# A change to a kernel

A Trainium2 kernel in Tile for eight cores. Each change is traced through the code before it is run; then its result is given, and at the end why.

## The inputs

From the reference program:

~~~python
kernel_name = 'mk_xattn_seq_d2_seqx_r2_630cf9'
~~~

The reference program's inputs, by name, type and shape, before any split over the cores:

~~~text
x: bfloat16 [32, 224, 512]
ctx_512: bfloat16 [32, 750, 256]
L0_xattn_Wq: bfloat16 [512, 512]
L0_xattn_bq: bfloat16 [512]
L0_xattn_Wk: bfloat16 [256, 512]
L0_xattn_bk: bfloat16 [512]
L0_xattn_Wv: bfloat16 [256, 512]
L0_xattn_bv: bfloat16 [512]
L0_xattn_gamma: bfloat16 [512]
L0_xattn_beta: bfloat16 [512]
L1_xattn_Wq: bfloat16 [512, 512]
L1_xattn_bq: bfloat16 [512]
L1_xattn_Wk: bfloat16 [256, 512]
L1_xattn_bk: bfloat16 [512]
L1_xattn_Wv: bfloat16 [256, 512]
L1_xattn_bv: bfloat16 [512]
L1_xattn_gamma: bfloat16 [512]
L1_xattn_beta: bfloat16 [512]
~~~

## The kernel

This version passes the check below.

~~~python
import math
import concourse.bass as bass
from concourse import mybir
from concourse.libnrt import (
    PhysicalAddress,
    get_dma_mask_from_physical,
    logical_to_physical_core_id,
)
from concourse.masks import make_identity
AF = mybir.ActivationFunctionType
ALU = mybir.AluOpType
BF = mybir.dt.bfloat16
F32 = mybir.dt.float32
PSUM = bass.MemoryType.PSUM
NB = 4
T = 224
TH = 112
M = 750
MP = 125
NJ = 6
E = 512
L = 256
SCALE = 1.0 / math.sqrt(E)
EPS = 1e-6
def input_shard_spec():
    b = (("core_a", "core_b", "hbm"), None, None)
    return {"x": b, "ctx_512": b}
def kernel(tc, ins, outs):
    nc = tc.nc
    out = outs[0]
    nc.scalar.preload_act_table_set("natural_log_exp_and_others")
    with (
        tc.tile_pool(name="const", bufs=1) as cp,
        tc.tile_pool(name="work", bufs=2) as wp,
        tc.tile_pool(name="ps", bufs=1, space=PSUM) as pp,
    ):
        wq, wk, wv, bkc, gb, bb = {}, {}, {}, {}, {}, {}
        W = {(l, n): ins[f"L{l}_xattn_{n}"][:] for l in (0, 1) for n in ("Wq", "Wk", "Wv", "bk", "bv", "gamma", "beta")}
        for l in (0, 1):
            wq[l] = cp.tile([128, 4, E], BF, name=f"wq{l}")
            wk[l] = cp.tile([128, 2, E], BF, name=f"wk{l}")
            wv[l] = cp.tile([128, 2, E], BF, name=f"wv{l}")
            bkc[l] = cp.tile([128, 4], BF, name=f"bkc{l}")
            gb[l] = cp.tile([TH, E], BF, name=f"gb{l}")
            bb[l] = cp.tile([TH, E], BF, name=f"bb{l}")
        gcol = cp.tile([128, 4], BF, name="gcol")
        xn = cp.tile([113, 2 * NB, E], BF, name="xn")
        yn = cp.tile([113, 2 * NB, E], BF, name="yn")
        cn = cp.tile([MP, NB, NJ, L], BF, name="cn")
        def load_w(l):
            nc.sync.dma_start(out=wk[l][:], in_=W[l, "Wk"].rearrange("(k p) e -> p k e", p=128))
            nc.sync.dma_start(out=bkc[l][:], in_=W[l, "bk"].rearrange("(k p) -> p k", p=128))
            nc.sync.dma_start(out=wq[l][:], in_=W[l, "Wq"].rearrange("(k p) e -> p k e", p=128))
        def load_b(b):
            nc.sync.dma_start(out=xn[0:TH, 2 * b:2 * b + 2, :], in_=ins["x"][b].rearrange("(h p) e -> p h e", p=TH))
            nc.sync.dma_start(out=cn[:, b], in_=ins["ctx_512"][b].rearrange("(j p) l -> p j l", p=MP))
        with tc.manual_schedule(engines={mybir.EngineType.PE, mybir.EngineType.Activation, mybir.EngineType.DVE}):
            wz = cp.tile([128, 512], BF, name="wz")
            nc.vector.memset(wz[:], 0.0)
            wps = pp.tile([128, 512], F32, name="tr", bufs=1)
            for _ in range(9):
                nc.tensor.matmul(wps[:], wz[:, 0:128], wz[:], start=True, stop=True)
            load_w(0)
            load_b(0)
            load_b(1)
            nc.sync.dma_start(out=wv[0][:], in_=W[0, "Wv"].rearrange("(k p) e -> p k e", p=128))
            nc.gpsimd.dma_start(out=xn[TH:113, :, :], in_=W[0, "bv"].unsqueeze(0).unsqueeze(0).to_broadcast([1, 2 * NB, E]))
            nc.gpsimd.dma_start(out=yn[TH:113, :, :], in_=W[1, "bv"].unsqueeze(0).unsqueeze(0).to_broadcast([1, 2 * NB, E]))
            nc.gpsimd.dma_start(out=gcol[:], in_=W[0, "gamma"].rearrange("(k p) -> p k", p=128))
            load_b(2)
            load_b(3)
            load_w(1)
            for l in (0, 1):
                if l == 1:
                    nc.sync.dma_start(out=wv[1][:], in_=W[1, "Wv"].rearrange("(k p) e -> p k e", p=128))
                nc.sync.dma_start(out=gb[l][:], in_=W[l, "gamma"].unsqueeze(0).to_broadcast([TH, E]))
                nc.sync.dma_start(out=bb[l][:], in_=W[l, "beta"].unsqueeze(0).to_broadcast([TH, E]))
            idn = cp.tile([128, 128], BF, name="idn")
            make_identity(nc, idn[:])
            ipat = cp.tile([113, 2, TH], BF, name="ipat")
            for h in range(2):
                nc.vector.tensor_copy(ipat[:, h, :], idn[0:113, 0:TH])
            ipat_fix = ipat
            epsc = cp.tile([128, 1], F32, name="epsc")
            nc.vector.memset(epsc[:], EPS)
            rz = [cp.tile([MP, NJ, 113], BF, name=f"rz{i}") for i in range(2)]
            for t in rz:
                nc.vector.memset(t[:], 0.0)
            ctxT = cp.tile([128, NB, 2, NJ, 128], BF, name="ctxT")
            xT = [cp.tile([128, 4, NB * T], BF, name=f"xT{l}") for l in (0, 1)]
            def tpose(dst, src, on_act):
                if on_act:
                    nc.scalar.activation(dst, src, AF.Copy)
                else:
                    nc.vector.tensor_copy(dst, src)
            A = [cp.tile([128, 4, L], BF, name=f"A{l}") for l in (0, 1)]
            arep = [cp.tile([128, 4, 128], BF, name=f"arep{l}") for l in (0, 1)]
            wT = {}
            def w_tk(l):
                wqT = wp.tile([128, 4, 4, 128], BF, name="wqT")
                wkT = wp.tile([128, 4, L + 1], BF, name="wkT")
                wT[l] = (wqT, wkT)
                tk = pp.tile([128, 4, L], BF, name="tr", bufs=1)
                for ft in range(4):
                    for lt in range(2):
                        nc.tensor.transpose(tk[:, ft, lt * 128:lt * 128 + 128], wk[l][:, lt, ft * 128:ft * 128 + 128], idn[:])
                nc.vector.tensor_copy(wkT[:, 0:2, 0:L], tk[:, 0:2, :])
                nc.scalar.activation(wkT[:, 2:4, 0:L], tk[:, 2:4, :], AF.Copy)
                nc.vector.tensor_copy(wkT[:, :, L], bkc[l][:])
            def w_tq(l, q):
                wqT = wT[l][0]
                tq = pp.tile([128, 2, 4, 128], BF, name="pr", bufs=2)
                for i in range(2):
                    for ft in range(4):
                        et = 2 * q + i
                        nc.tensor.transpose(tq[:, i, ft, :], wq[l][:, et, ft * 128:ft * 128 + 128], idn[:])
                nc.vector.tensor_copy(wqT[:, 2 * q], tq[:, 0])
                nc.scalar.activation(wqT[:, 2 * q + 1], tq[:, 1], AF.Copy)
            def w_a(l, et):
                wqT, wkT = wT[l]
                if l == 0:
                    ap = pp.tile([128, 512], F32, name="qk", bufs=1) if et % 2 == 0 else pp.tile([128, 512], F32, name="pc", bufs=1)
                else:
                    ap = pp.tile([128, 512], F32, name="tr", bufs=1)
                for ft in range(4):
                    nc.tensor.matmul(ap[:, 0:L + 1], wqT[:, et, ft, :], wkT[:, ft, :], start=(ft == 0), stop=(ft == 3))
                if l == 0:
                    nc.scalar.activation(A[l][:, et, :], ap[:, 0:L], AF.Copy)
                    nc.vector.tensor_copy(arep[l][:, et, :], ap[:, L:L + 1].to_broadcast([128, 128]))
                else:
                    nc.vector.tensor_scalar(A[l][:, et, :], ap[:, 0:L], gcol[:, et:et + 1], None, op0=ALU.mult)
                    nc.vector.tensor_scalar(arep[l][:, et, :], ap[:, L:L + 1].to_broadcast([128, 128]),
                                            gcol[:, et:et + 1], None, op0=ALU.mult)
            def prep_x(b):
                t = pp.tile([128, 4, 2, TH], BF, name="tr", bufs=1)
                for h in range(2):
                    for et in range(4):
                        nc.tensor.transpose(t[:, et, h, :], xn[0:TH, 2 * b + h, et * 128:et * 128 + 128], idn[0:TH, 0:TH])
                nc.vector.tensor_copy(xT[0][:, :, b * T:b * T + T], t[:].rearrange("p e h t -> p e (h t)"))
            def prep_c(b, lt, on_act):
                t = pp.tile([128, 8, 128], BF, name="pr", bufs=2)
                for j in range(NJ):
                    nc.tensor.transpose(t[:, j, 0:MP], cn[:, b, j, lt * 128:lt * 128 + 128], idn[0:MP, 0:MP])
                tpose(ctxT[:, b, lt, :, 0:MP], t[:, 0:NJ, 0:MP], on_act)
            class Step:
                def __init__(self, l, b):
                    self.l, self.b = l, b
                def q(self):
                    l, b = self.l, self.b
                    qk = pp.tile([128, 2, T], F32, name="qk", bufs=1)
                    for lt in range(2):
                        for et in range(4):
                            nc.tensor.matmul(qk[:, lt, :], A[l][:, et, lt * 128:lt * 128 + 128],
                                             xT[l][:, et, b * T:b * T + T], start=(et == 0), stop=(et == 3))
                    sp = pp.tile([128, 512], F32, name="sp", bufs=1)
                    for et in range(4):
                        nc.tensor.matmul(sp[:, 0:T], arep[l][:, et, :], xT[l][:, et, b * T:b * T + T],
                                         start=(et == 0), stop=(et == 3))
                    self.qkT = wp.tile([128, 2, T], BF, name="qkT")
                    nc.scalar.activation(self.qkT[:], qk[:], AF.Copy)
                    self.sb = wp.tile([128, T], F32, name="sb")
                    nc.scalar.activation(self.sb[:], sp[:, 0:T], AF.Copy)
                    self.lo = wp.tile([MP, NJ, T], F32, name="lo")
                    self.nm = wp.tile([MP, NJ], F32, name="nm")
                    self.zs = wp.tile([MP, NJ], F32, name="zs")
                    self.P = wp.tile([MP, NJ, T], BF, name="P")
                    self.lg = {}
                def logits(self, jp):
                    lg = self.lg[jp] = pp.tile([MP, 2, 256], F32, name="lg", bufs=2)
                    for i in range(2):
                        j = 2 * jp + i
                        for lt in range(2):
                            nc.tensor.matmul(lg[:, i, 0:T], ctxT[:, self.b, lt, j, 0:MP], self.qkT[:, lt, :],
                                             start=(lt == 0), stop=(lt == 1))
                def ttr(self, j):
                    nc.vector.tensor_tensor_reduce(self.lo[:, j, :], self.lg[j // 2][:, j % 2, 0:T], self.sb[0:MP, :],
                                                   -SCALE, 3.0e38, op0=ALU.add, op1=ALU.min,
                                                   accum_out=self.nm[:, j:j + 1])
                def ex(self, j):
                    nc.scalar.activation(self.P[:, j, :], self.lo[:, j, :], AF.Exp, bias=self.nm[:, j:j + 1], scale=-1.0,
                                         accum_out=self.zs[:, j:j + 1])
                def rc(self):
                    self.r = wp.tile([MP, NJ], F32, name="r")
                    nc.vector.reciprocal(self.r[:], self.zs[:])
                    self.rz = rz[self.b % 2]
                    nc.vector.tensor_copy(self.rz[:, :, TH], self.r[:])
                    self.cs_t = wp.tile([MP, NJ, L], BF, name="cs")
                def cs(self, j):
                    nc.vector.tensor_scalar(self.cs_t[:, j, :], cn[:, self.b, j, :], self.r[:, j:j + 1], None, op0=ALU.mult)
                def p1(self):
                    p1 = pp.tile([128, 512], F32, name="sp", bufs=1)
                    for j in range(NJ):
                        nc.tensor.matmul(p1[0:113, 0:T], self.rz[:, j, :], self.P[:, j, :],
                                         start=(j == 0), stop=(j == NJ - 1))
                    self.lm = wp.tile([113, 2, TH], BF, name="lm")
                    nc.vector.tensor_tensor(self.lm[:], p1[0:113, 0:T].rearrange("p (h t) -> p h t", h=2), ipat[:],
                                            op=ALU.add)
                def pc(self, lt):
                    if lt == 0:
                        self.pc_t = pp.tile([128, 2, T], F32, name="pc", bufs=1)
                    for j in range(NJ):
                        nc.tensor.matmul(self.pc_t[:, lt, :], self.cs_t[:, j, lt * 128:lt * 128 + 128], self.P[:, j, :],
                                         start=(j == 0), stop=(j == NJ - 1))
                def pcev(self):
                    self.pcT = wp.tile([128, 2, T], BF, name="pcT")
                    nc.scalar.activation(self.pcT[:], self.pc_t[:], AF.Copy)
                def pr(self, h):
                    l, b = self.l, self.b
                    res = xn if l == 0 else yn
                    if h == 0:
                        self.st = wp.tile([TH, 2, 6], F32, name="st")
                        self.mv = wp.tile([TH, 2, 2], F32, name="mv")
                        self.rs_t = wp.tile([TH, 2], F32, name="rs")
                        self.nmr = wp.tile([TH, 2], F32, name="nmr")
                        self.n = wp.tile([TH, 2, E], BF, name="n")
                        self.prs = {}
                    pr = self.prs[h] = pp.tile([TH, E], F32, name="pr", bufs=2)
                    nc.tensor.matmul(pr[:], self.lm[:, h, :], res[:, 2 * b + h, :], start=True, stop=False)
                    for lt in range(2):
                        nc.tensor.matmul(pr[:], self.pcT[:, lt, h * TH:h * TH + TH], wv[l][:, lt, :],
                                         start=False, stop=(lt == 1))
                def bn(self, h):
                    nc.vector.bn_stats(self.st[:, h, :], self.prs[h][:])
                    nc.vector.bn_aggr(self.mv[:, h, :], self.st[:, h, :])
                def rs(self, h0=0, h1=2):
                    rs, mv = self.rs_t[:, h0:h1], self.mv[:, h0:h1]
                    nc.scalar.activation(rs, mv[:, :, 1], AF.Ln, bias=epsc[0:TH, :])
                    nc.scalar.activation(rs, rs, AF.Exp, scale=-0.5)
                    nc.vector.scalar_tensor_tensor(self.nmr[:, h0:h1], mv[:, :, 0], -1.0, rs, op0=ALU.mult, op1=ALU.mult)
                def norm(self, h):
                    nc.scalar.activation(self.n[:, h, :], self.prs[h][:], AF.Identity, bias=self.nmr[:, h:h + 1],
                                         scale=self.rs_t[:, h:h + 1])
                def ntr(self):
                    t = pp.tile([128, 4, 2, TH], BF, name="tr", bufs=1)
                    for h in range(2):
                        for et in range(4):
                            nc.tensor.transpose(t[:, et, h, :], self.n[:, h, et * 128:et * 128 + 128], idn[0:TH, 0:TH])
                    nc.vector.tensor_copy(xT[1][:, :, self.b * T:self.b * T + T], t[:].rearrange("p e h t -> p e (h t)"))
                def affine(self, h, eng):
                    g = wp.tile([TH, E], BF, name="g")
                    eng.tensor_tensor(g[:], self.n[:, h, :], gb[self.l][:], op=ALU.mult)
                    if self.l == 0:
                        dst = yn[0:TH, 2 * self.b + h, :]
                    else:
                        p = [p for p in pieces[self.b] if p[0] <= h < p[1]][0]
                        dst = fin[self.b, p][:, h - p[0], :]
                    eng.tensor_tensor(dst, g[:], bb[self.l][:], op=ALU.add)
            pieces = {b: [(0, 2)] for b in range(NB)}
            pieces[NB - 1] = [(0, 1), (1, 2)]
            recv = {(b, p): cp.tile([TH, 8, p[1] - p[0], E], BF, name=f"recv{b}_{p[0]}") for b in range(NB) for p in pieces[b]}
            keys = list(recv)
            fin = {(b, p): cp.tile([TH, p[1] - p[0], E], BF, name=f"fin{b}_{p[0]}") for b, p in keys}
            def send(cc, b, pc):
                key = (b, pc)
                h0, h1 = pc
                rv, sem = recv[key], cc.sems[keys.index(key)]
                for arm in tc.SwitchCoreId([mybir.EngineType.Pool, mybir.EngineType.SP], n=128):
                    me = arm.logical % 8
                    base = arm.logical - me
                    root = logical_to_physical_core_id(base, arm.node_id_4)
                    if me:
                        pa = PhysicalAddress.from_phys(root, node_id=arm.node_id_4)
                        cc.remote_dma(rv[:, me], fin[key][:], remote_sem=sem, pid=pa.pnc,
                                      routing_id=pa.rid,
                                      dma_engine_mask=get_dma_mask_from_physical(arm.pa.phys, root))
                    else:
                        if key == keys[0]:
                            cc.wait_entry_barrier(synchronizes=[t[:] for t in recv.values()])
                        n_inc = 0
                        for k in range(1, 8):
                            src = logical_to_physical_core_id(base + k, arm.node_id_4)
                            n_inc += bin(get_dma_mask_from_physical(src, root)).count("1")
                        ov = out[:].rearrange("(r b) (h p) e -> p r b h e", b=NB, p=TH)
                        nc.sync.dma_start(out=ov[:, 0, b, h0:h1], in_=fin[key][:])
                        cc.wait_inc(sem, n_inc, acquire=[rv[:]])
                        for h in range(h0, h1):
                            nc.sync.dma_start(out=ov[:, 1:8, b, h], in_=rv[:, 1:8, h - h0])
            S = [Step(0, b) for b in range(NB)] + [Step(1, b) for b in range(NB)]
            w_tk(0)
            w_tq(0, 0)
            w_tq(0, 1)
            prep_x(0)
            for et in range(4):
                w_a(0, et)
            prep_c(0, 0, False)
            prep_c(0, 1, True)
            S[0].q()
            prep_x(1)
            prep_c(1, 0, False)
            prep_c(1, 1, True)
            with tc.collective(replica_groups=[list(range(8))], shared_outs=[t[:] for t in recv.values()],
                               sems=len(keys)) as cc:
                for i in range(-1, 8):
                    nx = S[i + 1] if i + 1 < 8 else None
                    cu = S[i] if i >= 0 else None
                    pv = S[i - 1] if i >= 1 else None
                    qq = S[i + 2] if i + 2 < 8 else None
                    if nx:
                        nx.logits(0)
                        nx.logits(1)
                        nx.ttr(0)
                        nx.ex(0)
                    if pv:
                        pv.rs()
                    if nx:
                        nx.ttr(1)
                        nx.ex(1)
                    if cu:
                        cu.p1()
                    if pv:
                        pv.norm(0)
                    if nx:
                        nx.ttr(2)
                        nx.ex(2)
                    if cu:
                        cu.pc(0)
                    if pv:
                        pv.norm(1)
                    if nx:
                        nx.logits(2)
                        nx.ttr(3)
                        nx.ex(3)
                        nx.ttr(4)
                        nx.ttr(5)
                    if cu:
                        cu.pc(1)
                        cu.pcev()
                    if nx:
                        nx.ex(4)
                        nx.ex(5)
                    if pv:
                        if pv.l == 0:
                            pv.ntr()
                            pv.affine(0, nc.gpsimd)
                            pv.affine(1, nc.gpsimd)
                        else:
                            pv.affine(0, nc.gpsimd)
                            pv.affine(1, nc.vector)
                            for p in pieces[pv.b]:
                                send(cc, pv.b, p)
                    if i == -1:
                        prep_x(2)
                        prep_c(2, 0, False)
                        prep_c(2, 1, True)
                    if i == 0:
                        prep_x(3)
                        prep_c(3, 0, False)
                        prep_c(3, 1, True)
                    if i == 1:
                        w_tk(1)
                        w_tq(1, 0)
                        w_tq(1, 1)
                        for et in range(4):
                            w_a(1, et)
                    if qq:
                        qq.q()
                    if nx:
                        nx.rc()
                        for j in range(3):
                            nx.cs(j)
                    if cu:
                        cu.pr(0)
                        cu.bn(0)
                        cu.pr(1)
                    if nx:
                        for j in range(3, 6):
                            nx.cs(j)
                    if cu:
                        cu.bn(1)
                la = S[7]
                for h, p in enumerate(pieces[NB - 1]):
                    la.rs(h, h + 1)
                    la.norm(h)
                    la.affine(h, nc.vector)
                    send(cc, NB - 1, p)
~~~

## The check

Each version is built for the chip and then run in the instruction-level simulator with its race detector on. The run must end, and the outputs must be finite and agree with the reference within bounds. A version can fail by a data race, a semaphore race, a deadlock, NaN or inf, wrong values, a read of memory that it has not written, or a refusal by the build. The simulator fills memory that was never written with NaN and refuses most reads of bytes that still belong to an earlier tile. Tile gives a tile its slot at its first write; tiles of one tag take their slots in the order in which the code first writes them, while other ready work may be reordered; a deadlock over slots is found when the kernel is built.

## Change 1, to the kernel above

~~~diff
--- before.py
+++ after.py
@@ -54,7 +54,7 @@
         def load_b(b):
             nc.sync.dma_start(out=xn[0:TH, 2 * b:2 * b + 2, :], in_=ins["x"][b].rearrange("(h p) e -> p h e", p=TH))
             nc.sync.dma_start(out=cn[:, b], in_=ins["ctx_512"][b].rearrange("(j p) l -> p j l", p=MP))
-        with tc.manual_schedule(engines={mybir.EngineType.PE, mybir.EngineType.Activation, mybir.EngineType.DVE}):
+        with tc.manual_schedule(engines={mybir.EngineType.PE, mybir.EngineType.Activation, mybir.EngineType.DVE, mybir.EngineType.Pool}):
             wz = cp.tile([128, 512], BF, name="wz")
             nc.vector.memset(wz[:], 0.0)
             wps = pp.tile([128, 512], F32, name="tr", bufs=1)
@@ -68,8 +68,8 @@
             nc.gpsimd.dma_start(out=yn[TH:113, :, :], in_=W[1, "bv"].unsqueeze(0).unsqueeze(0).to_broadcast([1, 2 * NB, E]))
             nc.gpsimd.dma_start(out=gcol[:], in_=W[0, "gamma"].rearrange("(k p) -> p k", p=128))
             load_b(2)
+            load_w(1)
             load_b(3)
-            load_w(1)
             for l in (0, 1):
                 if l == 1:
                     nc.sync.dma_start(out=wv[1][:], in_=W[1, "Wv"].rearrange("(k p) e -> p k e", p=128))
@@ -81,8 +81,8 @@
             for h in range(2):
                 nc.vector.tensor_copy(ipat[:, h, :], idn[0:113, 0:TH])
             ipat_fix = ipat
-            epsc = cp.tile([128, 1], F32, name="epsc")
-            nc.vector.memset(epsc[:], EPS)
+            halfc = cp.tile([128, 1], F32, name="halfc")
+            nc.vector.memset(halfc[:], -0.5)
             rz = [cp.tile([MP, NJ, 113], BF, name=f"rz{i}") for i in range(2)]
             for t in rz:
                 nc.vector.memset(t[:], 0.0)
@@ -96,6 +96,8 @@
             A = [cp.tile([128, 4, L], BF, name=f"A{l}") for l in (0, 1)]
             arep = [cp.tile([128, 4, 128], BF, name=f"arep{l}") for l in (0, 1)]
             wT = {}
+            gcolf = cp.tile([128, 4], F32, name="gcolf")
+            banks = {"lg": 2, "qk": 1, "sp": 1, "pc": 1, "pr": 2, "tr": 1}
             def w_tk(l):
                 wqT = wp.tile([128, 4, 4, 128], BF, name="wqT")
                 wkT = wp.tile([128, 4, L + 1], BF, name="wkT")
@@ -104,44 +106,49 @@
                 for ft in range(4):
                     for lt in range(2):
                         nc.tensor.transpose(tk[:, ft, lt * 128:lt * 128 + 128], wk[l][:, lt, ft * 128:ft * 128 + 128], idn[:])
-                nc.vector.tensor_copy(wkT[:, 0:2, 0:L], tk[:, 0:2, :])
-                nc.scalar.activation(wkT[:, 2:4, 0:L], tk[:, 2:4, :], AF.Copy)
-                nc.vector.tensor_copy(wkT[:, :, L], bkc[l][:])
-            def w_tq(l, q):
+                def ev():
+                    nc.vector.tensor_copy(wkT[:, 0:2, 0:L], tk[:, 0:2, :])
+                    nc.scalar.activation(wkT[:, 2:4, 0:L], tk[:, 2:4, :], AF.Copy)
+                    nc.vector.tensor_copy(wkT[:, :, L], bkc[l][:])
+                    if l:
+                        nc.vector.tensor_copy(gcolf[:], gcol[:])
+                return ev
+            def w_tq(l, q, bank):
                 wqT = wT[l][0]
-                tq = pp.tile([128, 2, 4, 128], BF, name="pr", bufs=2)
+                tq = pp.tile([128, 2, 4, 128], BF, name=bank, bufs=banks[bank])
                 for i in range(2):
                     for ft in range(4):
                         et = 2 * q + i
                         nc.tensor.transpose(tq[:, i, ft, :], wq[l][:, et, ft * 128:ft * 128 + 128], idn[:])
-                nc.vector.tensor_copy(wqT[:, 2 * q], tq[:, 0])
-                nc.scalar.activation(wqT[:, 2 * q + 1], tq[:, 1], AF.Copy)
-            def w_a(l, et):
+                def ev():
+                    nc.vector.tensor_copy(wqT[:, 2 * q], tq[:, 0])
+                    nc.scalar.activation(wqT[:, 2 * q + 1], tq[:, 1], AF.Copy)
+                return ev
+            def w_a(l, et, bank):
                 wqT, wkT = wT[l]
-                if l == 0:
-                    ap = pp.tile([128, 512], F32, name="qk", bufs=1) if et % 2 == 0 else pp.tile([128, 512], F32, name="pc", bufs=1)
-                else:
-                    ap = pp.tile([128, 512], F32, name="tr", bufs=1)
+                ap = pp.tile([128, 512], F32, name=bank, bufs=banks[bank])
                 for ft in range(4):
                     nc.tensor.matmul(ap[:, 0:L + 1], wqT[:, et, ft, :], wkT[:, ft, :], start=(ft == 0), stop=(ft == 3))
-                if l == 0:
-                    nc.scalar.activation(A[l][:, et, :], ap[:, 0:L], AF.Copy)
-                    nc.vector.tensor_copy(arep[l][:, et, :], ap[:, L:L + 1].to_broadcast([128, 128]))
-                else:
-                    nc.vector.tensor_scalar(A[l][:, et, :], ap[:, 0:L], gcol[:, et:et + 1], None, op0=ALU.mult)
-                    nc.vector.tensor_scalar(arep[l][:, et, :], ap[:, L:L + 1].to_broadcast([128, 128]),
-                                            gcol[:, et:et + 1], None, op0=ALU.mult)
+                def ev():
+                    if l == 0:
+                        nc.scalar.activation(A[l][:, et, :], ap[:, 0:L], AF.Copy)
+                        nc.vector.tensor_copy(arep[l][:, et, :], ap[:, L:L + 1].to_broadcast([128, 128]))
+                    else:
+                        nc.scalar.activation(A[l][:, et, :], ap[:, 0:L], AF.Copy, scale=gcolf[:, et:et + 1])
+                        nc.vector.tensor_scalar(arep[l][:, et, :], ap[:, L:L + 1].to_broadcast([128, 128]),
+                                                gcolf[:, et:et + 1], None, op0=ALU.mult)
+                return ev
             def prep_x(b):
                 t = pp.tile([128, 4, 2, TH], BF, name="tr", bufs=1)
                 for h in range(2):
                     for et in range(4):
                         nc.tensor.transpose(t[:, et, h, :], xn[0:TH, 2 * b + h, et * 128:et * 128 + 128], idn[0:TH, 0:TH])
-                nc.vector.tensor_copy(xT[0][:, :, b * T:b * T + T], t[:].rearrange("p e h t -> p e (h t)"))
-            def prep_c(b, lt, on_act):
-                t = pp.tile([128, 8, 128], BF, name="pr", bufs=2)
+                return lambda: nc.vector.tensor_copy(xT[0][:, :, b * T:b * T + T], t[:].rearrange("p e h t -> p e (h t)"))
+            def prep_c(b, lt, on_act, bank="tr"):
+                t = pp.tile([128, 8, 128], BF, name=bank, bufs=banks[bank])
                 for j in range(NJ):
                     nc.tensor.transpose(t[:, j, 0:MP], cn[:, b, j, lt * 128:lt * 128 + 128], idn[0:MP, 0:MP])
-                tpose(ctxT[:, b, lt, :, 0:MP], t[:, 0:NJ, 0:MP], on_act)
+                return lambda: tpose(ctxT[:, b, lt, :, 0:MP], t[:, 0:NJ, 0:MP], on_act)
             class Step:
                 def __init__(self, l, b):
                     self.l, self.b = l, b
@@ -156,6 +163,9 @@
                     for et in range(4):
                         nc.tensor.matmul(sp[:, 0:T], arep[l][:, et, :], xT[l][:, et, b * T:b * T + T],
                                          start=(et == 0), stop=(et == 3))
+                    self.qk_t, self.s_t = qk, sp
+                def qev(self):
+                    qk, sp = self.qk_t, self.s_t
                     self.qkT = wp.tile([128, 2, T], BF, name="qkT")
                     nc.scalar.activation(self.qkT[:], qk[:], AF.Copy)
                     self.sb = wp.tile([128, T], F32, name="sb")
@@ -179,12 +189,14 @@
                 def ex(self, j):
                     nc.scalar.activation(self.P[:, j, :], self.lo[:, j, :], AF.Exp, bias=self.nm[:, j:j + 1], scale=-1.0,
                                          accum_out=self.zs[:, j:j + 1])
-                def rc(self):
-                    self.r = wp.tile([MP, NJ], F32, name="r")
-                    nc.vector.reciprocal(self.r[:], self.zs[:])
-                    self.rz = rz[self.b % 2]
+                def rc(self, j0, j1):
+                    if j0 == 0:
+                        self.r = wp.tile([MP, NJ], F32, name="r")
+                        self.rz = rz[self.b % 2]
+                        self.cs_t = wp.tile([MP, NJ, L], BF, name="cs")
+                    nc.vector.reciprocal(self.r[:, j0:j1], self.zs[:, j0:j1])
+                def rzc(self):
                     nc.vector.tensor_copy(self.rz[:, :, TH], self.r[:])
-                    self.cs_t = wp.tile([MP, NJ, L], BF, name="cs")
                 def cs(self, j):
                     nc.vector.tensor_scalar(self.cs_t[:, j, :], cn[:, self.b, j, :], self.r[:, j:j + 1], None, op0=ALU.mult)
                 def p1(self):
@@ -192,6 +204,9 @@
                     for j in range(NJ):
                         nc.tensor.matmul(p1[0:113, 0:T], self.rz[:, j, :], self.P[:, j, :],
                                          start=(j == 0), stop=(j == NJ - 1))
+                    self.p1_t = p1
+                def lmev(self):
+                    p1 = self.p1_t
                     self.lm = wp.tile([113, 2, TH], BF, name="lm")
                     nc.vector.tensor_tensor(self.lm[:], p1[0:113, 0:T].rearrange("p (h t) -> p h t", h=2), ipat[:],
                                             op=ALU.add)
@@ -222,11 +237,11 @@
                 def bn(self, h):
                     nc.vector.bn_stats(self.st[:, h, :], self.prs[h][:])
                     nc.vector.bn_aggr(self.mv[:, h, :], self.st[:, h, :])
-                def rs(self, h0=0, h1=2):
-                    rs, mv = self.rs_t[:, h0:h1], self.mv[:, h0:h1]
-                    nc.scalar.activation(rs, mv[:, :, 1], AF.Ln, bias=epsc[0:TH, :])
-                    nc.scalar.activation(rs, rs, AF.Exp, scale=-0.5)
-                    nc.vector.scalar_tensor_tensor(self.nmr[:, h0:h1], mv[:, :, 0], -1.0, rs, op0=ALU.mult, op1=ALU.mult)
+                def rs(self, h):
+                    rs, mv = self.rs_t[:, h:h + 1], self.mv[:, h, :]
+                    nc.gpsimd.tensor_scalar(rs, mv[:, 1:2], EPS, None, op0=ALU.add)
+                    nc.gpsimd.tensor_tensor(rs, rs, halfc[0:TH, :], op=ALU.pow)
+                    nc.gpsimd.tensor_scalar(self.nmr[:, h:h + 1], mv[:, 0:1], rs, -1.0, op0=ALU.mult, op1=ALU.mult)
                 def norm(self, h):
                     nc.scalar.activation(self.n[:, h, :], self.prs[h][:], AF.Identity, bias=self.nmr[:, h:h + 1],
                                          scale=self.rs_t[:, h:h + 1])
@@ -235,7 +250,8 @@
                     for h in range(2):
                         for et in range(4):
                             nc.tensor.transpose(t[:, et, h, :], self.n[:, h, et * 128:et * 128 + 128], idn[0:TH, 0:TH])
-                    nc.vector.tensor_copy(xT[1][:, :, self.b * T:self.b * T + T], t[:].rearrange("p e h t -> p e (h t)"))
+                    return lambda: nc.vector.tensor_copy(xT[1][:, :, self.b * T:self.b * T + T],
+                                                         t[:].rearrange("p e h t -> p e (h t)"))
                 def affine(self, h, eng):
                     g = wp.tile([TH, E], BF, name="g")
                     eng.tensor_tensor(g[:], self.n[:, h, :], gb[self.l][:], op=ALU.mult)
@@ -276,100 +292,106 @@
                         for h in range(h0, h1):
                             nc.sync.dma_start(out=ov[:, 1:8, b, h], in_=rv[:, 1:8, h - h0])
             S = [Step(0, b) for b in range(NB)] + [Step(1, b) for b in range(NB)]
-            w_tk(0)
-            w_tq(0, 0)
-            w_tq(0, 1)
-            prep_x(0)
+            w_tk(0)()
+            ev = [w_tq(0, 0, "pr"), w_tq(0, 1, "pr")]
+            ev.append(prep_x(0))
+            for e in ev:
+                e()
             for et in range(4):
-                w_a(0, et)
-            prep_c(0, 0, False)
-            prep_c(0, 1, True)
+                w_a(0, et, ("qk", "pc", "lg", "lg")[et])()
+            ev = [prep_c(0, 0, False, "pr"), prep_c(0, 1, True, "pr")]
             S[0].q()
-            prep_x(1)
-            prep_c(1, 0, False)
-            prep_c(1, 1, True)
+            for e in ev:
+                e()
+            S[0].qev()
+            fill = {
+                0: [lambda: prep_x(1), lambda: prep_c(1, 0, True), lambda: prep_c(1, 1, False), lambda: prep_x(2),
+                    lambda: prep_c(2, 0, True), lambda: prep_c(2, 1, False)],
+                1: [lambda: prep_x(3), lambda: w_tk(1), lambda: w_tq(1, 0, "tr"), lambda: w_tq(1, 1, "tr")],
+                2: [lambda: S[0].ntr(), lambda: prep_c(3, 0, True), lambda: prep_c(3, 1, False),
+                    lambda: w_a(1, 0, "tr"), lambda: w_a(1, 1, "tr"), lambda: w_a(1, 2, "tr")],
+                3: [lambda: w_a(1, 3, "tr"), lambda: None, lambda: S[1].ntr()],
+                4: [lambda: None, lambda: None, lambda: S[2].ntr()],
+                5: [lambda: None, lambda: None, lambda: S[3].ntr()],
+            }
             with tc.collective(replica_groups=[list(range(8))], shared_outs=[t[:] for t in recv.values()],
                                sems=len(keys)) as cc:
-                for i in range(-1, 8):
-                    nx = S[i + 1] if i + 1 < 8 else None
-                    cu = S[i] if i >= 0 else None
-                    pv = S[i - 1] if i >= 1 else None
-                    qq = S[i + 2] if i + 2 < 8 else None
+                for k in range(9):
+                    nx = S[k] if k < 8 else None
+                    pv = S[k - 1] if k >= 1 else None
+                    qq = S[k + 1] if k + 1 < 8 else None
+                    fl = list(fill.get(k, []))
+                    pend = []
+                    def filler():
+                        while pend:
+                            pend.pop()()
+                        if fl:
+                            e = fl.pop(0)()
+                            if e:
+                                pend.append(e)
+                    last = k == 8
+                    if pv:
+                        pv.lmev()
+                        pv.pcev()
                     if nx:
                         nx.logits(0)
                         nx.logits(1)
-                        nx.ttr(0)
-                        nx.ex(0)
-                    if pv:
-                        pv.rs()
-                    if nx:
-                        nx.ttr(1)
-                        nx.ex(1)
-                    if cu:
-                        cu.p1()
+                    if not pv:
+                        filler()
+                    if nx:
+                        for j in range(4):
+                            nx.ttr(j)
+                            nx.ex(j)
+                    if pv:
+                        pv.pr(0)
+                        pv.bn(0)
+                        pv.rs(0)
+                    filler()
+                    if nx:
+                        nx.logits(2)
                     if pv:
                         pv.norm(0)
                     if nx:
-                        nx.ttr(2)
-                        nx.ex(2)
-                    if cu:
-                        cu.pc(0)
-                    if pv:
-                        pv.norm(1)
-                    if nx:
-                        nx.logits(2)
-                        nx.ttr(3)
-                        nx.ex(3)
                         nx.ttr(4)
                         nx.ttr(5)
-                    if cu:
-                        cu.pc(1)
-                        cu.pcev()
-                    if nx:
                         nx.ex(4)
                         nx.ex(5)
-                    if pv:
-                        if pv.l == 0:
-                            pv.ntr()
-                            pv.affine(0, nc.gpsimd)
-                            pv.affine(1, nc.gpsimd)
-                        else:
-                            pv.affine(0, nc.gpsimd)
-                            pv.affine(1, nc.vector)
+                        nx.rc(0, 4)
+                        nx.cs(0)
+                    if pv:
+                        pv.pr(1)
+                        pv.bn(1)
+                        pv.rs(1)
+                    filler()
+                    if nx:
+                        for j in range(1, 4):
+                            nx.cs(j)
+                    if pv:
+                        pv.norm(1)
+                    if qq:
+                        qq.q()
+                    if nx:
+                        nx.rc(4, 6)
+                        nx.cs(4)
+                        nx.cs(5)
+                        nx.rzc()
+                    if qq:
+                        qq.qev()
+                    filler()
+                    if nx:
+                        nx.pc(0)
+                    filler()
+                    if nx:
+                        nx.pc(1)
+                    filler()
+                    if nx:
+                        nx.p1()
+                    filler()
+                    filler()
+                    assert not fl and not pend
+                    if pv:
+                        for h in range(2):
+                            pv.affine(h, nc.vector if last else nc.gpsimd)
+                        if pv.l == 1:
                             for p in pieces[pv.b]:
                                 send(cc, pv.b, p)
-                    if i == -1:
-                        prep_x(2)
-                        prep_c(2, 0, False)
-                        prep_c(2, 1, True)
-                    if i == 0:
-                        prep_x(3)
-                        prep_c(3, 0, False)
-                        prep_c(3, 1, True)
-                    if i == 1:
-                        w_tk(1)
-                        w_tq(1, 0)
-                        w_tq(1, 1)
-                        for et in range(4):
-                            w_a(1, et)
-                    if qq:
-                        qq.q()
-                    if nx:
-                        nx.rc()
-                        for j in range(3):
-                            nx.cs(j)
-                    if cu:
-                        cu.pr(0)
-                        cu.bn(0)
-                        cu.pr(1)
-                    if nx:
-                        for j in range(3, 6):
-                            nx.cs(j)
-                    if cu:
-                        cu.bn(1)
-                la = S[7]
-                for h, p in enumerate(pieces[NB - 1]):
-                    la.rs(h, h + 1)
-                    la.norm(h)
-                    la.affine(h, nc.vector)
-                    send(cc, NB - 1, p)
~~~

### Trace

1. The diff in order.
- `manual_schedule` gains Pool. `load_w(1)` moves ahead of `load_b(3)` on SP.
- `epsc` goes; `halfc` ([128,1] F32, -0.5) comes. `gcolf` ([128,4] F32) and `banks` are new.
- `w_tk`, `w_tq`, `w_a`, `prep_x`, `prep_c` and `ntr` return their evacuation as a closure. `w_a(0,2)` and `w_a(0,3)` use tag `lg`; later preps use `tr`.
- `w_a` for l=1 evacuates by ScalarE with `scale=gcolf[...]`.
- `q`/`qev`, `p1`/`lmev` and `rc`/`rzc` are split; `rc` works in parts 0:4 and 4:6.
- `rs(h)` is now three Pool instructions, one of them `pow`.
- The main loop becomes `for k in range(9)` with `fill`, `filler()` and `pend`. The tail for `S[7]` goes.

2. PSUM space. Tags: lg 2, qk 1, sp 1, pc 1, pr 2, tr 1, eight banks in all. The largest tiles, `[128,2,4,128]` BF and `[128,512]` F32, take 2048 bytes, one bank each. The tag set is unchanged and fits. SBUF gains a few bytes per partition.

3. Prologue. `w_tk(0)()` evacuates `tr` before `prep_x(0)` takes it. Two `w_tq` tiles fill both `pr` slots, `prep_x(0)` takes `tr`, and then `for e in ev: e()` evacuates all three. Each `w_a(0, et, ...)()` is evacuated at once. `prep_c(0,...,"pr")` finds both `pr` slots drained. `S[0].q()` needs `A[0]`, `arep[0]` and `xT[0]` for b=0, all written by then. `qk` was released by the evacuation of `w_a(0,0)`; `sp` is fresh. `S[0].qev()` runs before the loop, so `qkT` exists for `logits(0)`.

4. k=0: `pv` is None. Could the third `lg` tile block PE? `logits(2)` needs the slot of `lg[0]`, whose readers `ttr(0)` and `ttr(1)` sit earlier on DVE and depend only on `logits(0)` and `sb`. It does not block. The extra `if not pv: filler()` gives eight calls for six items: prep_x(1), prep_c(1,0), prep_c(1,1), prep_x(2), prep_c(2,0), prep_c(2,1). Call 7 drains the last closure, so `assert not fl and not pend` holds. `S[1].q()` comes after call 3; `xT[0]` for b=1 was evacuated in call 2.

5. Does any filler take `tr` before the previous tile is evacuated? `while pend: pend.pop()()` comes before `fl.pop(0)()`, so each closure is emitted before the next `tr` tile is written. Pending work never crosses an iteration. A `lambda: None` returns None and nothing is appended. This closes.

6. The shared `sp` bank. The first writes run S0.q, S1.q, S0.p1, S2.q, S1.p1. In trip k, `qq.q()` needs the release of `p1` of S[k-1], whose reader `pv.lmev()` opens the trip. `nx.p1()` needs the release of the `q` tile of S[k+1], evacuated by `qq.qev()` before it. At k=7 there is no `qq`; `p1` waits on `lmev` of S[6], already emitted. `pc` is similar: `pv.pcev()` comes before `nx.pc(0)`. For `pr`, the two tiles are read by `bn` and `norm` in their own trip, before the next trip writes those slots. No slot cycle appears.

7. k=1 fillers: prep_x(3), w_tk(1), two w_tq, then drained. k=2 has seven calls for six items: S[0].ntr, prep_c(3,0), prep_c(3,1), w_a(1,0..2), with the last drained in call 7. k=3: `w_a(1,3)` at call 1, its evacuation at call 2, then `S[4].q()`. So all four `A[1]` and `arep[1]` parts exist before that read, and `xT[1]` for b=0 came from S[0].ntr at k=2. `ctxT` for b=3 was evacuated in k=2, ahead of `S[3].logits` at k=3. S[1].ntr at k=3, S[2].ntr at k=4 and S[3].ntr at k=5 come before S[5].q, S[6].q and S[7].q at k=4, 5 and 6. All producers are in time.

8. Tag `n` has two slots. Could a late `ntr` hold one? S[2].n is first written at k=3 and needs S[0].n free: its affine was at the end of k=1 and its `ntr` at k=2. S[4].n at k=5 needs S[2]'s `ntr`, at k=4. S[5].n at k=6 needs S[3]'s, at k=5. Each release comes earlier in program order. `r` and `cs_t` persist across the two `rc` calls as one tile, and `rzc` reads all six columns only after `rc(4,6)`.

9. Engine cycles with Pool now in order. Trip k: PE logits(0), logits(1), pr(0); DVE lmev, ttr 0..3, bn(0); Pool rs(0); ACT pcev, ex 0..3, norm(0). `pr(0)` needs `lm` and `pcT`, issued at the trip's head. `rs(0)` queues behind the previous trip's affines, which need only the previous `norm`. `ex(4)` follows `norm(0)` on ACT, while `logits(2)`, on PE, does not wait for it except through ready data. No loop arises.

10. Pool also appears in `SwitchCoreId` inside `send`. Could a root wait there starve later `rs`? The first send is at k=5, and peers' writes depend on the peers' own work plus the entry barrier. A root Pool stall would delay `rs` on the root only; no printed line makes a peer wait on the root's later `rs`. Keys are sent in order, b=0 first, so the barrier under `key == keys[0]` comes first. The engine on which `wait_inc` sits and how the collective's ready signal is placed are not printed.

11. Legality of `rs`. Operands `mv`, `rs_t`, `nmr` and `halfc` are SBUF F32 [112,1]; no PSUM is touched, which the Trainium skill's PSUM page forbids to GpSimd. All three instructions work on the same partitions, so each Q7 core reads only its own earlier writes. The semaphore dependencies come from the tracking. `tensor_tensor(..., op=ALU.pow)` on Pool: the Trainium skill does not say whether `pow` is accepted, so a build refusal remains possible. Values: (var+EPS)^-0.5 equals exp(-0.5·ln(var+EPS)), with a positive base; `nmr` = mean·rs·(-1), as before.

12. Legality of `AF.Copy` with `scale=gcolf[...]`. The Trainium skill's ScalarE page allows scale as a [128,1] per-partition pointer operand; its tables page says Copy gets special operand handling without excluding this. `gcolf` is F32, written in `w_tk(1)`'s closure at k=1, call 3; its first read is at k=2. `gcol` comes from a Pool DMA before that.

13. Accumulation groups. In `pc_t`, the lt=0 group ends before the lt=1 group's `start` clears the bank's bits, and the filler between them writes `tr`, another bank. `qk` and `lg` groups are also sequential. Partial sums survive.

14. Tail, k=8: `lmev`, `pcev`, `pr`, `bn`, `rs`, `norm` for S[7], affines on DVE into the `fin` pieces (0,1) and (1,2), then both sends. `rz` is zero outside column 112, written by `rzc` before `p1`. No use of `epsc` remains. Every output row is sent.

15. Weighing. No data hazard, slot cycle or missing producer was found. The riskiest new access is `S[4].q()` reading `A[1][:, 3]`; the `lambda: None` at call 2 of k=3 drains its evacuation first. The residual doubts are `pow` on Pool and Pool's manual order around the collective, neither shown to fail. The forecast is a pass.

Verdict before the run: it passes the check (chance of passing: 80 in 100).

### Result

The version passed the check.

## Why change 1 passed

A near version read memory that it had not written, or went out of bounds:

~~~text
concourse.bass_interp.WorkerFailure: Worker process crashed during simulation: 1 (exit code 1), 2 (exit code 1), 3 (exit code 1), 4 (exit code 1), 5 (exit code 1), 6 (exit code 1), 7 (exit code 1), 8 (exit code 1)
Worker 1 raised RuntimeError: Attempt to read data for sbuf tensor A1_175 (id: 32) accessed memory that's uninitialized
(The other workers' errors are in this exception's `raised`, and on stderr.)
~~~

From that version to this one:

~~~diff
--- before.py
+++ after.py
@@ -310,6 +310,6 @@
                 1: [lambda: prep_x(3), lambda: w_tk(1), lambda: w_tq(1, 0, "tr"), lambda: w_tq(1, 1, "tr")],
                 2: [lambda: S[0].ntr(), lambda: prep_c(3, 0, True), lambda: prep_c(3, 1, False),
-                    lambda: w_a(1, 0, "tr"), lambda: w_a(1, 1, "tr")],
-                3: [lambda: w_a(1, 2, "tr"), lambda: w_a(1, 3, "tr"), lambda: None, lambda: S[1].ntr()],
+                    lambda: w_a(1, 0, "tr"), lambda: w_a(1, 1, "tr"), lambda: w_a(1, 2, "tr")],
+                3: [lambda: w_a(1, 3, "tr"), lambda: None, lambda: S[1].ntr()],
                 4: [lambda: None, lambda: None, lambda: S[2].ntr()],
                 5: [lambda: None, lambda: None, lambda: S[3].ntr()],
~~~

The tightest spot is trip k=3, where `qq.q()` is `S[4].q()`, the first read of `A[1]` and `arep[1]`. `w_a` now only issues the matmuls; its `ev()` writes `A[l][:, et, :]`, and `filler()` runs that closure one call later, at `pend.pop()()`. Two of a trip's filler calls come before `qq.q()` when `pv` exists.

In the near version, fill 3 began with `w_a(1, 2, "tr")` and `w_a(1, 3, "tr")`. Call 2 drained the first and issued the second, whose closure ran only at call 3, after `qq.q()`. `S[4].q()` therefore read `A[1][:, 3, ...]` before anything had written it. The message names `A1_175` as uninitialized and gives no index, but the closures of parts 0 to 2 had run by then, so by the code only part 3 was still unwritten.

Here `w_a(1, 2, "tr")` is the sixth item of fill 2, issued at call 6 and drained at call 7. In k=3, call 1 issues `w_a(1, 3, "tr")`, and call 2 drains it and takes `lambda: None`. All four parts are written before the read. Dependencies come from the history of a tile's accesses, so a read emitted ahead of its writer gets no dependency on it, and the message shows the simulator refusing that read.

On a chip. No chip run of this version is shown, and a pass in the simulator leaves that open.

The trace in hindsight. The forecast was right. Step 7 decided it, and step 15 named the exact access. Three side remarks are false. Step 15 says the `lambda: None` drains the evacuation; `while pend: pend.pop()()` at call 2 drains it, whatever item that call takes next. Step 9 says the affines "need only the previous `norm`"; `affine` also reads `gb[self.l]` and `bb[self.l]`, loaded by DMA, and takes a `g` slot. Step 11 says "each Q7 core reads only its own earlier writes"; `mv` is written by `nc.vector.bn_aggr`. None of them closes a cycle or leaves a read unordered. Step 11's `pow` on Pool rested on an unprinted rule; the result settles that the build takes it. Step 10 left open where `wait_inc` sits: by default it executes nothing and holds no engine; later accesses of `rv` on that core wait for the count.

To carry over. When evacuations become closures drained by a later filler call, count the filler calls before each consumer. The last producer must have been drained, not merely issued, before the line that reads its result.
